# A change to a kernel

A Trainium2 kernel in raw Bass. Each change is traced through the code before it is run; then its result is given, and at the end why.

## The inputs

From the reference program:

~~~python
kernel_name = 'mk_flamingo_gated_d1_seqx_r8_6d6b5d'
~~~

The reference program's inputs, by name, type and shape:

~~~text
x: float32 [4, 256, 256]
ctx_1024: float32 [4, 256, 128]
g_xattn: float32 [1]
g_ffn: float32 [1]
L0_xattn_Wq: float32 [128, 128]
L0_xattn_bq: float32 [128]
L0_xattn_Wk: float32 [128, 128]
L0_xattn_bk: float32 [128]
L0_ffn_rw1: float32 [256, 128]
L0_ffn_rw2: float32 [128, 8]
L0_ffn_w1: float32 [8, 256, 1024]
L0_ffn_b1: float32 [8, 1024]
L0_ffn_w2: float32 [8, 1024, 256]
L0_ffn_b2: float32 [8, 256]
~~~

## The kernel

This version passes the check below. Parts that the changes do not touch are left out, as marked.

~~~python
import concourse.bass as bass
from concourse import mybir
from contextlib import ExitStack
P = 128
B, L, D = 4, 256, 256
C = 128
TOK = B * L
T = TOK // P
N_EXP, HID, TOPK = 8, 1024, 2
DC = D // P
HC = HID // P
RH = 128
EPS = 1e-5
BLOCKS = (TOPK * TOK + N_EXP + N_EXP * (P - 1)) // P
SLOTS = 1 << (BLOCKS * P - 1).bit_length()
ROWS_X = 1 + TOK + N_EXP
ZERO_TOKEN = 1 + TOK
SECOND = 2 * TOK
ROWS_Y = SECOND + TOK + 1
SKIP = 8 * TOK
QPE = 4
QUARTERS = QPE * N_EXP
QW = D * HID // P // 2
RING = 6
BIG = 1e30
C_ID, C_UP, C_IOTA = 0, P, 2 * P
C_DESC = 3 * P
C_LT = C_DESC + N_EXP
C_THR = C_LT + N_EXP * N_EXP
C_BLK = C_THR + N_EXP + 1
C_TOK = C_BLK + BLOCKS
C_DUM = C_TOK + T
C_ALL = C_DUM + 1
def flamingo_moe_kernel(nc, x, ctx_in, g_x, g_f, Wq, bq, Wk, bk, rw1, rw2, w1, b1, w2, b2, consts, out):
    F32, F16, BF16, I32 = mybir.dt.float32, mybir.dt.float16, mybir.dt.bfloat16, mybir.dt.int32
    ALU = mybir.AluOpType
    ACT = mybir.ActivationFunctionType
    X = mybir.AxisListType.X
    ctx = ExitStack()
    with ctx:
        def sb(name, shape, dt):
            return ctx.enter_context(nc.sbuf_tensor(name, shape, dt))
        def sem(name):
            return ctx.enter_context(nc.semaphore(name))
        x_table = nc.dram_tensor("x_table", [ROWS_X, 2 * D], F16, kind="Internal").ap()
        y_table = nc.dram_tensor("y_table", [ROWS_Y, D], F32, kind="Internal").ap()
        w_hi = sb("w_hi", [P, QUARTERS, QW], F16)
        w_lo = sb("w_lo", [P, QUARTERS, QW], BF16)
        w1_hi, w1_lo = [w[:, :, :].rearrange("p (e q) n -> p e q n", q=QPE) for w in (w_hi, w_lo)]
        w2_hi, w2_lo = [w[:, :, :].rearrange("p (e j q) (c n) -> p e j (q c) n", j=2, q=2, n=D) for w in (w_hi, w_lo)]
        stage = sb("stage", [P, RING, QW], F32)
        w1_words = [w[:, :, :].bitcast(mybir.dt.int32).rearrange("p (e q) n -> p e (q n)", q=QPE) for w in (w_hi, w_lo)]
        w1f = stage[:, 0:4, :].rearrange("p (u h) n -> p u h n", u=2)
        w1f_hi = [w1f[:, u, 0, :].bitcast(F16).rearrange("p (d n) -> p d n", d=DC) for u in range(2)]
        w1f_lo = [w1f[:, u, 1, :].bitcast(BF16).rearrange("p (d n) -> p d n", d=DC) for u in range(2)]
        y_in = stage[:, :, :].rearrange("p a (b n) -> p (a b) n", n=D)
        cst = sb("cst", [P, C_ALL], F32)
        xs = sb("xs", [P, T, D], F32)
        lnx = sb("lnx", [P, T, D], F32)
        cf = sb("cf", [P, T, C], F32)
        cfT = sb("cfT", [P, TOK], F32)
        qT = sb("qT", [P, TOK], F32)
        kT = sb("kT", [P, TOK], F32)
        prob = sb("prob", [P, 2, 2, L], F32)
# ... lines 65 to 80 left out
        tg = sb("tg", [P, 2], F32)
# ... lines 82 to 86 left out
        rinv = sb("rinv", [P, T], F32)
        ident16 = sb("ident16", [P, P], F16)
        identb = sb("identb", [P, P], BF16)
        upper16 = sb("upper16", [P, P], F16)
        ones16 = sb("ones16", [P, P], F16)
        iota16 = sb("iota16", [P, P], F16)
        col0 = sb("col0", [P, P], F16)
        te = [P, T, N_EXP]
        tmp = cf[:, :, :].rearrange("p t n -> p (t n)")
        TE = T * N_EXP
        lg2 = tmp[:, 0:TE].rearrange("p (t e) -> p t e", t=T)
        sc = tmp[:, TE:2 * TE].rearrange("p (t e) -> p t e", t=T)
        slotb = tmp[:, 2 * TE:3 * TE].rearrange("p (t e) -> p t e", t=T)
        sprod = tmp[:, 3 * TE:5 * TE].rearrange("p (k t e) -> p k t e", k=TOPK, t=T)
        dcat = tmp[:, 5 * TE:7 * TE].rearrange("p (k t e) -> p k t e", k=TOPK, t=T)
        ebge = tmp[:, 7 * TE:7 * TE + BLOCKS * N_EXP].rearrange("p (b e) -> p b e", b=BLOCKS)
        dlg = sb("dlg", te, F32)
        elg = sb("elg", te, F32)
        top = sb("top", [P, TOPK, T], F32)
        pick = sb("pick", [P, TOPK, T], F32)
        E16 = sb("E16", [P, TOPK, T, N_EXP], F16)
        M16 = sb("M16", [P, 2 * T - 1, N_EXP], F16)
        tot = sb("tot", [P, TOPK, N_EXP], F32)
        nexp = sb("nexp", [P, N_EXP], F32)
        ge = sb("ge", [P, N_EXP, N_EXP + 1], F32)
# ... lines 112 to 119 left out
        blk_f = sb("blk_f", [P, TOPK * T], F32)
        r_f = sb("r_f", [P, TOPK * T], F32)
        scol = sb("scol", [P, 1], F32)
        dumb = sb("dumb", [P, BLOCKS], F16)
        oh = lnT[:, :, :, :].rearrange("p a b n -> p (a b n)").bitcast(F16)
        ohb = oh[:, 0:TOPK * T * BLOCKS].rearrange("p (k n) -> p k n", n=BLOCKS)
        ohr = prob[:, :, :, :].rearrange("p a b n -> p (a b n)").bitcast(F16).rearrange(
            "p (k n) -> p k n", n=P)
        ebf = sb("ebf", [P, BLOCKS], F32)
        eb = sb("eb", [P, BLOCKS], I32)
        gidx = sb("gidx", [P, BLOCKS], I32)
        yidx = sb("yidx", [P, BLOCKS], I32)
        yt1 = sb("yt1", [P, BLOCKS], F32)
        yt2 = sb("yt2", [P, BLOCKS], F32)
        gcol = sb("gcol", [P, 2], I32)
        ycol = sb("ycol", [P, 2], I32)
        held = sb("held", [P, 1], F32)
        warm = sb("warm", [P, 1], F32)
        z = sb("z", [P, T], F32)
        wk = sb("wk", [P, TOPK, T], F32)
        act_f = sb("act_f", [P, TOPK, N_EXP], F32)
        cat = sb("cat", [P, T, 2 * N_EXP], F32)
        catT = kT[0:2 * N_EXP, :]
        xg = probT[:, :, :, :].rearrange("p a b n -> p (a b n)").bitcast(F16).rearrange(
            "p (u n) -> p u n", u=4)
        xT = cfT[:, 0:2 * D].bitcast(F16).rearrange("p (u n) -> p u n", u=2)
        lnx_flat = lnx[:, :, :].rearrange("p t n -> p (t n)")
        hidden = [lnx_flat[:, 0:HID], lnx_flat[:, HID:2 * HID]]
# ... lines 148 to 153 left out
        bank = [ctx.enter_context(nc.psum_tensor(f"bank{i}", [P, 512], F32)) for i in range(8)]
# ... lines 155 to 168 left out
        tg_ready = sem("tg_ready")
        tr_w, tr_ctx = sem("tr_w"), sem("tr_ctx")
        wT_ready, ctxT_a, ctxT_v = sem("wT_ready"), sem("ctxT_a"), sem("ctxT_v")
        q_done, k_done, q_ready, k_ready = sem("q_done"), sem("k_done"), sem("q_ready"), sem("k_ready")
        energy, max_ready, exp_ready, prob_ready = sem("energy"), sem("max_ready"), sem("exp_ready"), sem("prob_ready")
        tr_ln, lnT_ready, tr_p, probT_ready = sem("tr_ln"), sem("lnT_ready"), sem("tr_p"), sem("probT_ready")
        mixed, x2_ready, xn_ready = sem("mixed"), sem("x2_ready"), sem("xn_ready")
        tr_xn, xnT_ready, rh_done, rh_ready, logits = sem("tr_xn"), sem("xnT_ready"), sem("rh_done"), sem("rh_ready"), sem("logits")
        split_ready, table_sent = sem("split_ready"), [sem("table_sent0"), sem("table_sent1")]
        choice_ready, counted, onehot_ready, codes_done, index_ready = [
            sem(n) for n in ("choice_ready", "counted", "onehot_ready", "codes_done", "index_ready")]
        dlg_ready, elg_ready = sem("dlg_ready"), sem("elg_ready")
        w1_fetched = sem("w1_fetched")
        gcol_ready, ycol_ready = sem("gcol_ready"), sem("ycol_ready")
        gathered = [sem("gathered0"), sem("gathered1")]
        scattered = [sem("scattered0"), sem("scattered1")]
        tr_x, xT_ready, h_done, gelu_done, h_ready, y_done, y_ready = [
            sem(n) for n in ("tr_x", "xT_ready", "h_done", "gelu_done", "h_ready", "y_done", "y_ready")]
        tr_cat, catT_ready, in_cb, const_done, out_ready, out_sent = [
            sem(n) for n in ("tr_cat", "catT_ready", "in_cb", "const_done", "out_ready", "out_sent")]
        in_y = [sem(f"in_y{q}") for q in range(T // 2)]
        DVE_QUARTERS = (3, 7, 11, 15, 18, 27, 29, 30, 31)
        def by_dve(q):
            return q in DVE_QUARTERS
        def low_done(q):
            mine = [k for k in range(q + 1) if by_dve(k) == by_dve(q)]
            return (lo_dve if by_dve(q) else lo_pool), len(mine)
        JN = BLOCKS // 2
        block = ctx.enter_context(nc.Block())
        @block.sync
        def _(sp):
            sp.dma_start(cst[:, :], consts).then_inc(in_cst, 16)
            sp.dma_start(cf[:, :, :], ctx_in.rearrange("b (j p) c -> p (b j) c", p=P)).then_inc(in_ctx, 16)
            sp.dma_start(b1r, b1.rearrange("e (c p) -> (e c) p", p=P)).then_inc(in_bias, 16)
            sp.dma_start(cb[N_EXP:2 * N_EXP, :], b2).then_inc(in_bias, 16)
            sp.dma_start(xs[:, :, :], x.rearrange("b (j p) n -> p (b j) n", p=P)).then_inc(in_x, 16)
            sp.dma_start(rw1_s[:, :, :], rw1.rearrange("(d p) n -> p d n", p=P)).then_inc(in_router, 16)
            sp.dma_start(rw2_s[:, :], rw2).then_inc(in_router, 16)
            for q in range(QUARTERS):
                if q >= RING:
                    sp.wait_ge(hi_ready, q - RING + 1)
                    sp.wait_ge(*low_done(q - RING))
                e, half = q // QPE, q % 2
                if q % QPE < 2:
                    src = w1[e, P * half:P * half + P, :]
                    dst = stage[:, q % RING, :]
                else:
                    src = w2[e, HID // 2 * half:HID // 2 * (half + 1), :].rearrange("(c p) n -> p c n", p=P)
                    dst = stage[:, q % RING, :].rearrange("p (c n) -> p c n", n=D)
                sp.dma_start(dst, src).then_inc(in_w[q % RING], 16)
            for u in range(2):
                sp.wait_ge(scattered[u], 16 * JN)
            sp.dma_start(cb[0:N_EXP, :], y_table[ZERO_TOKEN:ZERO_TOKEN + N_EXP, :]).then_inc(in_cb, 16)
            for q in range(T // 2):
                for k in range(TOPK):
                    r0 = 1 + k * SECOND + 2 * q * P
                    sp.dma_start(y_in[:, k * T + 2 * q:k * T + 2 * q + 2, :],
                                 y_table[r0:r0 + 2 * P, :].rearrange("(t p) n -> p t n", p=P)
                                 ).then_inc(in_y[q], 16)
            for q in range(T // 2):
                sp.wait_ge(out_ready, 2 * q + 2)
                sp.dma_start(out.rearrange("b (j p) n -> p (b j) n", p=P)[:, 2 * q:2 * q + 2, :],
                             y_in[:, 2 * q:2 * q + 2, :]).then_inc(out_sent, 16)
            sp.wait_ge(out_sent, 16 * (T // 2))
        @block.gpsimd
        def _(pool):
            def lows(a, b):
                for q in range(a, b):
                    if by_dve(q):
                        continue
                    pool.wait_ge(hi_ready, q + 1)
                    nc.gpsimd.tensor_tensor(out=w_lo[:, q, :], in0=stage[:, q % RING, :], in1=w_hi[:, q, :],
                                            op=ALU.subtract).then_inc(lo_pool, 1)
            wait = pool.wait_ge
            def hold():
                nc.gpsimd.tensor_tensor(out=held[:, :], in0=cst[:, 0:1], in1=cst[:, 0:1], op=ALU.add)
            def gather(j, u):
                nc.gpsimd.tensor_copy(gcol[:, u:u + 1], gidx[:, bass.ds(2 * j + u, 1)]).then_inc(gcol_ready, 1)
                wait(gcol_ready, 2 * j + u + 1)
                hold()
                nc.gpsimd.indirect_dma_start(
                    out=xg[:, u, :], out_offset=None, in_=x_table,
                    in_offset=bass.IndirectOffsetOnAxis(ap=gcol[:, u:u + 1], axis=0)).then_inc(gathered[u], 16)
            def scatter(j, u):
                nc.gpsimd.tensor_copy(ycol[:, u:u + 1], yidx[:, bass.ds(2 * j + u, 1)]).then_inc(ycol_ready, 1)
                wait(ycol_ready, 2 * j + u + 1)
                wait(y_ready, 2 * j + u + 1)
                hold()
                nc.gpsimd.indirect_dma_start(
                    out=y_table, out_offset=bass.IndirectOffsetOnAxis(ap=ycol[:, u:u + 1], axis=0),
                    in_=ysb[:, u, :], in_offset=None, bounds_check=ROWS_Y - 1,
                    oob_is_err=False).then_inc(scattered[u], 16)
            lows(0, QUARTERS - QPE - 2)
            pool.wait_ge(index_ready, 1)
            pool.wait_ge(in_cst, 16)
            pool.wait_ge(zero_sent, 32)
            for u in range(2):
                pool.wait_ge(table_sent[u], 32)
            for u in range(2):
                gather(0, u)
            def pair(j, first=False, last=False):
                if not last:
                    for u in range(2):
                        if first:
                            lows(QUARTERS - QPE - 2 + 2 * u, QUARTERS - QPE + u * QPE)
                        wait(tr_x, 2 * j + u + 1)
                        wait(gathered[u], 16 * (j + 1))
                        gather(j + 1, u)
                if first:
                    wait(index_ready, 2)
                else:
                    if not isinstance(j, int) or j > 1:
                        wait(scattered[1], 16 * (j - 1))
                    scatter(j - 1, 1)
                    wait(scattered[0], 16 * j)
                scatter(j, 0)
            pair(0, first=True)
            pair(1)
            with pool.Fori(2, JN - 1) as j:
                pair(j)
            pair(JN - 1, last=True)
            wait(scattered[1], 16 * (JN - 1))
            scatter(JN - 1, 1)
        @block.scalar
        def _(act):
# ... lines 294 to 296 left out
            act.dma_start(bqk[:, 1:2], bk.rearrange("(p a) -> p a", a=1)).then_inc(in_wqk, 16)
            act.dma_start(gate[:, 0:1], g_x.rearrange("(o a) -> o a", a=1).broadcast_to([P, 1])).then_inc(in_gate, 16)
            act.dma_start(gate[:, 1:2], g_f.rearrange("(o a) -> o a", a=1).broadcast_to([P, 1])).then_inc(in_gate, 16)
            def high(a, b):
                for q in range(a, b):
                    act.wait_ge(in_w[q % RING], 16 * (q // RING + 1))
                    nc.scalar.activation(w_hi[:, q, :], stage[:, q % RING, :], ACT.Copy).then_inc(hi_ready, 1)
            def stds(n):
                act.wait_ge(var_ready, n)
                nc.scalar.activation(rstd[:, :], rstd[:, :], ACT.Sqrt).then_inc(std_ready, 1)
            act.wait_ge(zero_ready, 1)
            act.dma_start(x_table[0:1, :], zrow[0:1, :]).then_inc(zero_sent, 16)
            act.dma_start(x_table[ZERO_TOKEN:ROWS_X, :], zrow).then_inc(zero_sent, 16)
            nc.scalar.activation(warm[0:1, :], zrow[0:1, 0:1], ACT.Sqrt)
            act.wait_ge(tr_ctx, 2)
# ... lines 312 to 320 left out
            act.wait_ge(in_gate, 32)
            nc.scalar.activation(tg[:, :], gate[:, :], ACT.Tanh).then_inc(tg_ready, 1)
            e_bank = [1, 2, 0, 7]
            def exps(b):
                act.wait_ge(max_ready, b + 1)
                if b >= 2:
                    act.wait_ge(tr_p, b - 1)
                for j in range(2):
                    nc.scalar.activation(prob[:, b % 2, j, :], bank[e_bank[b]][:, L * j:L * j + L], ACT.Exp,
                                         bias=nmax[:, 2 * b + j:2 * b + j + 1],
                                         accum_out=rsum[:, 2 * b + j:2 * b + j + 1]).then_inc(exp_ready, 1)
            def probT_copy(b):
                act.wait_ge(tr_p, b + 1)
                if b >= 2:
                    act.wait_ge(mixed, b - 1)
                nc.scalar.activation(probT[:, b % 2, :, :], bank[e_bank[b]][:, :].rearrange("p (c n) -> p c n", c=2),
                                     ACT.Copy).then_inc(probT_ready, 1)
# ... lines 338 to 353 left out
            def xnT_copy(b):
                act.wait_ge(tr_xn, b + 1)
                if b >= 2:
                    act.wait_ge(rh_done, b - 1)
                nc.scalar.activation(xnT[:, b % 2, :, :], bank[e_bank[b]][:, :].rearrange("p (c n) -> p c n", c=2),
                                     ACT.Copy).then_inc(xnT_ready, 1)
            def router_gelu(b):
                act.wait_ge(rh_done, b + 1)
                if b >= 2:
                    act.wait_ge(logits, b - 1)
                nc.scalar.activation(rh[:, b % 2, :], bank[3 + b][:, 0:L], ACT.Gelu).then_inc(rh_ready, 1)
            def send(b):
                act.wait_ge(split_ready, b + 1)
                act.dma_start(x_table[1 + L * b:1 + L * b + L, :].rearrange("(j p) n -> p j n", p=P),
                              split[b][:, :, :]).then_inc(table_sent[b % 2], 16)
            xnT_copy(0)
            xnT_copy(1)
            router_gelu(0)
            high(16, 17)
            xnT_copy(2)
            router_gelu(1)
            high(17, 18)
            xnT_copy(3)
            high(18, 19)
            router_gelu(2)
            send(0)
            send(1)
            router_gelu(3)
            send(2)
            send(3)
            high(19, 25)
            act.wait_ge(dlg_ready, 1)
            nc.scalar.activation(elg[:, :, :], dlg[:, :, :], ACT.Exp).then_inc(elg_ready, 1)
            high(25, QUARTERS)
            nc.scalar.activation(warm[:, :], tg[:, 0:1], ACT.Gelu)
            act.wait_ge(index_ready, 1)
            def gelus(j, u):
                i = 2 * j + u
                e = act.value_load(eb[0:1, bass.ds(i, 1)], min_val=0, max_val=N_EXP - 1)
                if not isinstance(j, int) or j:
                    act.wait_ge(h_ready, 4 * i - 4)
                for half in range(2):
                    act.wait_ge(h_done, 2 * i + half + 1)
                    for c in range(4):
                        cc = 4 * half + c
                        last = nc.scalar.activation(hidden[u][:, cc * P:cc * P + P],
                                                    bank[(0 if u == 0 else 6) + half][:, c * P:c * P + P],
                                                    ACT.Gelu, bias=b1T[:, bass.ds(e * HC + cc, 1)])
                    last.then_inc(gelu_done, 1)
# ... lines 403 to 408 left out
        def _(dve):
            steps = [0]
            def step(ins):
                steps[0] += 1
                ins.then_inc(v_step, 1)
                dve.wait_ge(v_step, steps[0])
            def low(q):
                dve.wait_ge(hi_ready, q + 1)
                nc.vector.tensor_tensor(out=w_lo[:, q, :], in0=stage[:, q % RING, :], in1=w_hi[:, q, :],
                                        op=ALU.subtract).then_inc(lo_dve, 1)
            def stats(t0, t1):
                for t in range(t0, t1):
                    last = nc.vector.bn_stats(bns[:, t, :], xs[:, t, :])
                return last
            def aggregates(t0, t1, last):
                step(last)
                for t in range(t0, t1):
                    last = nc.vector.bn_aggr(mv[:, t, :], bns[:, t, :])
                step(last)
            def variances():
                nc.vector.tensor_scalar(rstd[:, :], mv[:, :, 1], EPS, None, ALU.add).then_inc(var_ready, 1)
            def inverse(n):
                dve.wait_ge(std_ready, n)
                step(nc.vector.reciprocal(rstd[:, :], rstd[:, :]))
            def normalise(t0, t1, ready):
                for t in range(t0, t1):
                    nc.vector.tensor_scalar(lnx[:, t, :], xs[:, t, :], mv[:, t, 0:1], rstd[:, t:t + 1],
                                            ALU.subtract, ALU.mult).then_inc(ready, 1)
            nc.vector.memset(zrow, 0.0).then_inc(zero_ready, 1)
            dve.wait_ge(tr_w, 1)
# ... lines 439 to 446 left out
            for h in range(2):
                dve.wait_ge(k_done, h + 1)
                nc.vector.tensor_scalar(kT[:, 512 * h:512 * h + 512], bank[5 + h][:, :], bqk[:, 1:2], None,
                                        ALU.add).then_inc(k_ready, 1)
            e_bank = [1, 2, 0, 7]
            def maxima(b):
                dve.wait_ge(energy, b + 1)
                nc.vector.tensor_reduce(out=nmax[:, 2 * b:2 * b + 2],
                                        in_=bank[e_bank[b]][:, :].rearrange("p (j n) -> p j n", j=2),
                                        axis=X, op=ALU.max, negate=True).then_inc(max_ready, 1)
            def probs(b):
                dve.wait_ge(exp_ready, 2 * b + 2)
                step(nc.vector.reciprocal(rinv[:, 2 * b:2 * b + 2], rsum[:, 2 * b:2 * b + 2]))
                for j in range(2):
                    last = nc.vector.tensor_scalar(prob[:, b % 2, j, :], prob[:, b % 2, j, :],
                                                   rinv[:, 2 * b + j:2 * b + j + 1], None, ALU.mult)
                last.then_inc(prob_ready, 1)
            def lnT_copy(b):
                dve.wait_ge(tr_ln, b + 1)
                if b >= 2:
                    dve.wait_ge(mixed, b - 1)
                nc.vector.tensor_copy(lnT[:, b % 2, :, :], bank[3 + b][:, :].rearrange("p (c n) -> p c n", c=2)
                                      ).then_inc(lnT_ready, 1)
            def residual(b):
                dve.wait_ge(mixed, b + 1)
                if b == 0:
                    dve.wait_ge(tg_ready, 1)
                nc.vector.scalar_tensor_tensor(out=xs[:, 2 * b:2 * b + 2, :],
                                               in0=bank[3 + b][:, :].rearrange("p (j n) -> p j n", j=2),
                                               scalar=tg[:, 0:1], in1=xs[:, 2 * b:2 * b + 2, :],
                                               op0=ALU.mult, op1=ALU.add).then_inc(x2_ready, 1)
            def stats_of(b):
                dve.wait_ge(x2_ready, b + 1)
                return stats(2 * b, 2 * b + 2)
# ... lines 481 to 512 left out
            for b in range(B):
# ... lines 514 to 518 left out
                nc.vector.tensor_tensor(out=lo_p, in0=lnx[:, 2 * b:2 * b + 2, :], in1=hi_p,
                                        op=ALU.subtract).then_inc(split_ready, 1)
                if b == 0:
                    low(15)
# ... lines 523 to 530 left out
            low(18)
            def e_bc(ap):
                return ap.unsqueeze(1).broadcast_to(te)
            def t_bc(ap):
                return ap.unsqueeze(2).broadcast_to(te)
            dve.wait_ge(logits, B)
# ... lines 537 to 547 left out
            nc.vector.tensor_tensor(out=M16[:, T - 1:2 * T - 1, :], in0=E16[:, 0, :, :], in1=E16[:, 1, :, :],
                                    op=ALU.add).then_inc(choice_ready, 1)
            nc.vector.tensor_tensor(out=dlg[:, :, :], in0=lg, in1=t_bc(top[:, 0, :]),
                                    op=ALU.subtract).then_inc(dlg_ready, 1)
            dve.wait_ge(counted, 1)
            step(nc.vector.tensor_reduce(out=nexp[:, :], in_=bank[2][:, 2 * P:2 * P + T * N_EXP].rearrange(
# ... lines 554 to 591 left out
            step(nc.vector.tensor_reduce(out=ebf[:, :], in_=ebge, axis=X, op=ALU.add))
            nc.vector.tensor_scalar(eb[:, :], ebf[:, :], float(N_EXP - 1), None, ALU.min)
            dve.wait_ge(codes_done, 1)
            code = bank[0][:, 0:BLOCKS]
            nc.vector.tensor_copy(gidx[:, :], code).then_inc(index_ready, 1)
            nc.vector.tensor_reduce(out=tot[:, :, :],
                                         in_=bank[2][:, P:2 * P].rearrange("p (k t e) -> p k e t", k=TOPK, t=T),
                                         axis=X, op=ALU.add)
            step(nc.vector.tensor_scalar(yt1[:, :], code, 0.0, float(SKIP), ALU.is_equal, ALU.mult))
            step(nc.vector.tensor_tensor(out=yt2[:, :], in0=yt1[:, :], in1=code, op=ALU.add))
            step(nc.vector.tensor_scalar(yt1[:, :], bank[0][:, BLOCKS:2 * BLOCKS], 0.0, float(SECOND),
                                         ALU.is_gt, ALU.mult))
            nc.vector.tensor_tensor(out=yidx[:, :], in0=yt1[:, :], in1=yt2[:, :], op=ALU.add).then_inc(index_ready, 1)
            dve.wait_ge(elg_ready, 1)
            step(nc.vector.tensor_reduce(out=z[:, :], in_=elg[:, :, :], axis=X, op=ALU.add))
            step(nc.vector.reciprocal(z[:, :], z[:, :]))
            step(nc.vector.tensor_tensor(out=sp2, in0=e2,
                                         in1=elg[:, :, :].rearrange("p t e -> p (t e)").unsqueeze(1).broadcast_to(kte),
                                         op=ALU.mult))
            step(nc.vector.tensor_reduce(out=wk[:, :, :], in_=sprod, axis=X, op=ALU.add))
            step(nc.vector.scalar_tensor_tensor(out=wk[:, :, :], in0=wk[:, :, :], scalar=tg[:, 1:2],
                                                in1=z[:, :].unsqueeze(1).broadcast_to([P, TOPK, T]),
                                                op0=ALU.mult, op1=ALU.mult))
            step(nc.vector.tensor_scalar(act_f[:, :, :], tot[:, :, :], 0.0, None, ALU.is_gt))
            for k in range(TOPK):
                step(nc.vector.tensor_tensor(out=dcat[:, k, :, :], in0=e_bc(act_f[:, k, :]), in1=E16[:, k, :, :],
                                             op=ALU.subtract))
                step(nc.vector.tensor_tensor(out=dcat[:, k, :, :], in0=dcat[:, k, :, :], in1=t_bc(wk[:, k, :]),
                                             op=ALU.mult))
                step(nc.vector.tensor_tensor(out=sprod[:, k, :, :], in0=e_bc(act_f[:, k, :]), in1=t_bc(wk[:, k, :]),
                                             op=ALU.mult))
            nc.vector.tensor_tensor(out=cat[:, :, 0:N_EXP], in0=dcat[:, 0, :, :], in1=dcat[:, 1, :, :], op=ALU.add)
            step(nc.vector.tensor_tensor(out=cat[:, :, N_EXP:2 * N_EXP], in0=sprod[:, 0, :, :], in1=sprod[:, 1, :, :],
                                         op=ALU.add))
            def xT_copy(j, u):
                i = 2 * j + u
                dve.wait_ge(tr_x, i + 1)
                if not isinstance(j, int) or j:
                    dve.wait_ge(h_done, 2 * i - 2)
                nc.vector.tensor_copy(xT[:, u, :].bitcast(I32),
                                      bank[2 + u][:, 0:D].bitcast(I32)).then_inc(xT_ready, 1)
            def hidden_split(j, u, half):
                i = 2 * j + u
                if half == 0 and (not isinstance(j, int) or j):
                    dve.wait_ge(y_done, i - 1)
                dve.wait_ge(gelu_done, 2 * i + half + 1)
                hs = hidden[u][:, 512 * half:512 * half + 512].rearrange("p (c n) -> p c n", n=P)
                hh, hl = h_hi[:, u, 4 * half:4 * half + 4, :], h_lo[:, u, 4 * half:4 * half + 4, :]
                nc.vector.tensor_copy(hh, hs).then_inc(h_ready, 1)
                dve.wait_ge(h_ready, 4 * i + 2 * half + 1)
                nc.vector.tensor_tensor(out=hl, in0=hs, in1=hh, op=ALU.subtract).then_inc(h_ready, 1)
            def y_copy(j, u):
                i = 2 * j + u
                dve.wait_ge(y_done, i + 1)
                if not isinstance(j, int) or j:
                    dve.wait_ge(scattered[u], 16 * j)
                nc.vector.tensor_copy(ysb[:, u, :], bank[4 + u][:, 0:D]).then_inc(y_ready, 1)
            def fetch_w1(i, u):
                e = dve.value_load(eb[0:1, bass.ds(i, 1)], min_val=0, max_val=N_EXP - 1)
                if not isinstance(i, int) or i > 3:
                    dve.wait_ge(h_done, 2 * i - 2)
                for h in range(2):
                    nc.vector.tensor_copy(w1f[:, u, h, :].bitcast(I32).unsqueeze(1),
                                          w1_words[h][:, bass.ds(e, 1), 0:QW]).then_inc(w1_fetched, 1)
            xT_copy(0, 0)
            low(27)
            xT_copy(0, 1)
            low(29)
            low(30)
            low(31)
            hidden_split(0, 0, 0)
            xT_copy(1, 0)
            hidden_split(0, 0, 1)
            dve.wait_ge(*low_done(QUARTERS - 1))
            dve.wait_ge(*low_done(QUARTERS - QPE))
            fetch_w1(2, 0)
            hidden_split(0, 1, 0)
            y_copy(0, 0)
            def pair(j, last=False):
                xT_copy(j, 1)
                hidden_split(j - 1, 1, 1)
                fetch_w1(2 * j + 1, 1)
                hidden_split(j, 0, 0)
                y_copy(j - 1, 1)
                if not last:
                    xT_copy(j + 1, 0)
                hidden_split(j, 0, 1)
                if not last:
                    fetch_w1(2 * j + 2, 0)
                hidden_split(j, 1, 0)
                y_copy(j, 0)
            with dve.Fori(1, JN - 1) as j:
                pair(j)
            pair(JN - 1, last=True)
            hidden_split(JN - 1, 1, 1)
            y_copy(JN - 1, 1)
            dve.wait_ge(tr_cat, 1)
            for half in range(2):
                nc.vector.tensor_copy(catT[:, 512 * half:512 * half + 512],
                                      bank[half][0:2 * N_EXP, :]).then_inc(catT_ready, 1)
            for q in range(T // 2):
# ... lines 693 to 699 left out
                for t in (2 * q, 2 * q + 1):
                    nc.vector.scalar_tensor_tensor(
                        out=y_in[:, t, :], in0=y_in[:, T + t, :], scalar=wk[:, 1, t:t + 1],
                        in1=y_in[:, t, :], op0=ALU.mult, op1=ALU.add).then_inc(out_ready, 1)
        @block.tensor
        def _(pe):
# ... lines 706 to 717 left out
            pe.wait_ge(in_bias, 32)
            tr(bank[7][:, 0:HC * N_EXP], b1r, cst[0:HC * N_EXP, C_ID:C_ID + HC * N_EXP]).then_inc(tr_w, 1)
            pe.wait_ge(wT_ready, 1)
            for h in range(2):
                if h == 0:
                    pe.wait_ge(ctxT_v, 1)
                else:
                    pe.wait_ge(ctxT_a, 1)
                mm(bank[3 + h][:, :], wqkT[:, 0, :], cfT[:, 512 * h:512 * h + 512], start=True, stop=True).then_inc(q_done, 1)
                mm(bank[5 + h][:, :], wqkT[:, 1, :], cfT[:, 512 * h:512 * h + 512], start=True, stop=True).then_inc(k_done, 1)
            def energies(b):
                pe.wait_ge(q_ready, b // 2 + 1)
                pe.wait_ge(k_ready, b // 2 + 1)
                if b == 3:
                    pe.wait_ge(wT_ready, 2)
                for j in range(2):
                    last = mm(bank[e_bank[b]][:, L * j:L * j + L], qT[:, L * b + P * j:L * b + P * j + P],
                              kT[:, L * b:L * b + L], start=True, stop=True)
                last.then_inc(energy, 1)
            def lnT_tr(b):
                pe.wait_ge(ln_ready, 2 * b + 2)
                pe.wait_ge(q_ready, 2)
                pe.wait_ge(k_ready, 2)
                for c in range(2):
                    for j in range(2):
                        last = tr(bank[3 + b][:, L * c + P * j:L * c + P * j + P], lnx[:, 2 * b + j, P * c:P * c + P], ident)
                last.then_inc(tr_ln, 1)
            def probT_tr(b):
                pe.wait_ge(prob_ready, b + 1)
                for c in range(2):
                    for j in range(2):
                        last = tr(bank[e_bank[b]][:, L * c + P * j:L * c + P * j + P], prob[:, b % 2, j, P * c:P * c + P], ident)
                last.then_inc(tr_p, 1)
            def mix(b):
                pe.wait_ge(lnT_ready, b + 1)
                pe.wait_ge(probT_ready, b + 1)
                for j in range(2):
                    for c in range(2):
                        last = mm(bank[3 + b][:, L * j:L * j + L], lnT[:, b % 2, c, P * j:P * j + P],
                                  probT[:, b % 2, c, :], start=(c == 0), stop=(c == 1))
                last.then_inc(mixed, 1)
# ... lines 759 to 773 left out
            def xnT_tr(b):
                pe.wait_ge(xn_ready, 2 * b + 2)
                for c in range(2):
                    for j in range(2):
                        last = tr(bank[e_bank[b]][:, L * c + P * j:L * c + P * j + P], lnx[:, 2 * b + j, P * c:P * c + P], ident)
                last.then_inc(tr_xn, 1)
            def router_hidden(b):
                pe.wait_ge(xnT_ready, b + 1)
                pe.wait_ge(x2_ready, b + 1)
                for c in range(DC):
                    last = mm(bank[3 + b][:, 0:L], rw1_s[:, c, :], xnT[:, b % 2, c, :], start=(c == 0), stop=(c == DC - 1))
                last.then_inc(rh_done, 1)
            def router_logits(b):
                pe.wait_ge(rh_ready, b + 1)
                for j in range(2):
                    t = 2 * b + j
                    last = mm(bank[1][:, t * N_EXP:(t + 1) * N_EXP], rh[:, b % 2, P * j:P * j + P], rw2_s[:, :],
                              start=True, stop=True)
                last.then_inc(logits, 1)
# ... lines 793 to 815 left out
            pe.wait_ge(onehot_ready, 1)
            mm(bank[0][:, 0:BLOCKS], col0[:, :], dumb[:, :], start=True, stop=False)
            for kt in range(TOPK * T):
                pe.wait_ge(onehot_ready, kt + 1)
                mm(bank[0][:, 0:BLOCKS], ohr[:, kt, :], ohb[:, kt, :], start=False, stop=(kt == TOPK * T - 1))
            for kt in range(T, TOPK * T):
                last = mm(bank[0][:, BLOCKS:2 * BLOCKS], ohr[:, kt, :], ohb[:, kt, :], start=(kt == T),
                          stop=(kt == TOPK * T - 1))
            last.then_inc(codes_done, 1)
            pe.wait_ge(index_ready, 2)
            def tokens_tr(j, u):
                pe.wait_ge(gathered[u], 16 * (j + 1))
                for c in range(2 * DC):
                    if c < DC:
                        last = tr(bank[2 + u][:, :].bitcast(F16)[:, P * c:P * c + P], xg[:, u, P * c:P * c + P], ident16[:, :])
                    else:
                        last = tr(bank[2 + u][:, :].bitcast(BF16)[:, P * c:P * c + P],
                                  xg[:, u, P * c:P * c + P].bitcast(BF16), identb[:, :])
                last.then_inc(tr_x, 1)
            def expert_of(i):
                return pe.value_load(eb[0:1, bass.ds(i, 1)], min_val=0, max_val=N_EXP - 1)
            experts = [pe.alloc_register(f"expert_{n}") for n in ("before", "even")]
            def load_experts(j):
                for k, r in enumerate(experts):
                    pe.load(r, eb[0:1, bass.ds(2 * j - 1 + k, 1)])
            def up(i, u, e, c):
                if c == 0:
                    pe.wait_ge(xT_ready, i + 1)
                    if e is None:
                        pe.wait_ge(w1_fetched, 2 * i - 2)
                xh = xT[:, u, 0:D].rearrange("p (d n) -> p d n", d=DC)
                xl = xT[:, u, D:2 * D].bitcast(BF16).rearrange("p (d n) -> p d n", d=DC)
                o = bank[(0 if u == 0 else 6) + c // 4][:, (c % 4) * P:(c % 4 + 1) * P]
                cs = slice(c * P, (c + 1) * P)
                for d in range(DC):
                    if e is None:
                        wh, wl = w1f_hi[u][:, d, cs], w1f_lo[u][:, d, cs]
                    else:
                        wh, wl = w1_hi[:, bass.ds(e, 1), d, cs], w1_lo[:, bass.ds(e, 1), d, cs]
                    mm(o, wh, xh[:, d, :], start=(d == 0), stop=False)
                    mm(o, wh, xl[:, d, :], start=False, stop=False)
                    last = mm(o, wl, xh[:, d, :], start=False, stop=(d == DC - 1))
                if c % 4 == 3:
                    last.then_inc(h_done, 1)
            def down(i, u, e, c):
                if c % 4 == 0:
                    pe.wait_ge(h_ready, 4 * i + c // 2 + 2)
                o = bank[4 + u][:, 0:D]
                mm(o, h_hi[:, u, c, :], w2_hi[:, bass.ds(e, 1), 1, c, :], start=(c == 0), stop=False)
                mm(o, h_hi[:, u, c, :], w2_lo[:, bass.ds(e, 1), 1, c, :], start=False, stop=False)
                last = mm(o, h_lo[:, u, c, :], w2_hi[:, bass.ds(e, 1), 1, c, :], start=False, stop=(c == HC - 1))
                if c == HC - 1:
                    last.then_inc(y_done, 1)
            tokens_tr(0, 0)
            pe.wait_ge(*low_done(QPE - 1))
            pe.wait_ge(*low_done(QPE - 2))
            tokens_tr(0, 1)
            for c in range(HC):
                up(0, 0, 0, c)
            pe.wait_ge(*low_done(2 * QPE - 1))
            pe.wait_ge(*low_done(2 * QPE - 2))
            tokens_tr(1, 0)
            e1 = expert_of(1)
            for c in range(HC):
                up(1, 1, e1, c)
                down(0, 0, 0, c)
            pe.wait_ge(*low_done(QUARTERS - 1))
            pe.wait_ge(*low_done(QUARTERS - QPE))
            def pair(j, last=False):
                i = 2 * j
                ea, eb_ = [pe.snap(r, min_val=0, max_val=N_EXP - 1) for r in experts]
                tokens_tr(j, 1)
                for c in range(HC):
                    up(i, 0, None, c)
                    down(i - 1, 1, ea, c)
                if not last:
                    load_experts(j + 1)
                    tokens_tr(j + 1, 0)
                for c in range(HC):
                    up(i + 1, 1, None, c)
                    down(i, 0, eb_, c)
            load_experts(1)
            with pe.Fori(1, JN - 1) as j:
                pair(j)
            pair(JN - 1, last=True)
            el = expert_of(BLOCKS - 1)
            def residual_to(q):
                mm(bank[(2, 3, 6, 7)[q]][:, :], ident, xs[:, 2 * q:2 * q + 2, :].rearrange("p t n -> p (t n)"),
                   start=True, stop=False)
            residual_to(0)
            for c in range(HC):
# ... lines 907 to 921 left out
_INS = ['x', 'ctx_1024', 'g_xattn', 'g_ffn', 'L0_xattn_Wq', 'L0_xattn_bq', 'L0_xattn_Wk', 'L0_xattn_bk',
# ... lines 923 to 938 left out
def kernel(**inputs):
# ... lines 940 to 945 left out
    for name in _INS:
        a = _np.ascontiguousarray(inputs[name])
        arrays[f"in_{name}"] = a
        args.append(nc.dram_tensor(f"in_{name}", a.shape, _mybir.dt.from_np(a.dtype), kind="ExternalInput").ap())
    a = shape_constants()
    arrays["in_consts"] = a
    args.append(nc.dram_tensor("in_consts", a.shape, _mybir.dt.from_np(a.dtype), kind="ExternalInput").ap())
    args.append(nc.dram_tensor("out_0", (B, L, D), _mybir.dt.float32, kind="ExternalOutput").ap())
# ... lines 954 to 957 left out
~~~

## The check

Each version is built for the chip and then run in the instruction-level simulator with its race detector on. The run must end, and the outputs must be finite and agree with the reference within bounds. A version can fail by a data race, a semaphore race, a deadlock, NaN or inf, wrong values, a read of memory that it has not written, or a refusal by the build. The simulator fills memory that was never written with NaN and refuses most reads of bytes that still belong to an earlier tile.

## Change 1, to the kernel above

~~~diff
--- before.py
+++ after.py
@@ -50,7 +50,8 @@
         w2_hi, w2_lo = [w[:, :, :].rearrange("p (e j q) (c n) -> p e j (q c) n", j=2, q=2, n=D) for w in (w_hi, w_lo)]
         stage = sb("stage", [P, RING, QW], F32)
         w1_words = [w[:, :, :].bitcast(mybir.dt.int32).rearrange("p (e q) n -> p e (q n)", q=QPE) for w in (w_hi, w_lo)]
-        w1f = stage[:, 0:4, :].rearrange("p (u h) n -> p u h n", u=2)
+        FETCH_SLOT = QUARTERS % RING
+        w1f = stage[:, FETCH_SLOT:FETCH_SLOT + 4, :].rearrange("p (u h) n -> p u h n", u=2)
         w1f_hi = [w1f[:, u, 0, :].bitcast(F16).rearrange("p (d n) -> p d n", d=DC) for u in range(2)]
         w1f_lo = [w1f[:, u, 1, :].bitcast(BF16).rearrange("p (d n) -> p d n", d=DC) for u in range(2)]
         y_in = stage[:, :, :].rearrange("p a (b n) -> p (a b) n", n=D)
@@ -97,8 +98,8 @@
         lg2 = tmp[:, 0:TE].rearrange("p (t e) -> p t e", t=T)
         sc = tmp[:, TE:2 * TE].rearrange("p (t e) -> p t e", t=T)
         slotb = tmp[:, 2 * TE:3 * TE].rearrange("p (t e) -> p t e", t=T)
-        sprod = tmp[:, 3 * TE:5 * TE].rearrange("p (k t e) -> p k t e", k=TOPK, t=T)
-        dcat = tmp[:, 5 * TE:7 * TE].rearrange("p (k t e) -> p k t e", k=TOPK, t=T)
+        sprod = qT[:, 2 * L - 4 * TE:2 * L - 2 * TE].rearrange("p (k t e) -> p k t e", k=TOPK, t=T)
+        dcat = qT[:, 2 * L - 2 * TE:2 * L].rearrange("p (k t e) -> p k t e", k=TOPK, t=T)
         ebge = tmp[:, 7 * TE:7 * TE + BLOCKS * N_EXP].rearrange("p (b e) -> p b e", b=BLOCKS)
         dlg = sb("dlg", te, F32)
         elg = sb("elg", te, F32)
@@ -131,7 +132,7 @@
         yidx = sb("yidx", [P, BLOCKS], I32)
         yt1 = sb("yt1", [P, BLOCKS], F32)
         yt2 = sb("yt2", [P, BLOCKS], F32)
-        gcol = sb("gcol", [P, 2], I32)
+        gcol = sb("gcol", [P, 4], I32)
         ycol = sb("ycol", [P, 2], I32)
         held = sb("held", [P, 1], F32)
         warm = sb("warm", [P, 1], F32)
@@ -187,13 +188,19 @@
         tr_cat, catT_ready, in_cb, const_done, out_ready, out_sent = [
             sem(n) for n in ("tr_cat", "catT_ready", "in_cb", "const_done", "out_ready", "out_sent")]
         in_y = [sem(f"in_y{q}") for q in range(T // 2)]
-        DVE_QUARTERS = (3, 7, 11, 15, 18, 27, 29, 30, 31)
+        DVE_QUARTERS = (3, 7, 11, 15, 18, 27, 28, 29, 30)
+        LATE = 25
         def by_dve(q):
             return q in DVE_QUARTERS
         def low_done(q):
             mine = [k for k in range(q + 1) if by_dve(k) == by_dve(q)]
             return (lo_dve if by_dve(q) else lo_pool), len(mine)
+        def wait_weights(engine, q):
+            for dve in (False, True):
+                engine.wait_ge(*low_done(max(k for k in range(q + 1) if by_dve(k) == dve)))
         JN = BLOCKS // 2
+        def xg_slot(j, u):
+            return 2 + u if isinstance(j, int) and j == 1 else u
         block = ctx.enter_context(nc.Block())
         @block.sync
         def _(sp):
@@ -243,12 +250,13 @@
             def hold():
                 nc.gpsimd.tensor_tensor(out=held[:, :], in0=cst[:, 0:1], in1=cst[:, 0:1], op=ALU.add)
             def gather(j, u):
-                nc.gpsimd.tensor_copy(gcol[:, u:u + 1], gidx[:, bass.ds(2 * j + u, 1)]).then_inc(gcol_ready, 1)
+                s = xg_slot(j, u)
+                nc.gpsimd.tensor_copy(gcol[:, s:s + 1], gidx[:, bass.ds(2 * j + u, 1)]).then_inc(gcol_ready, 1)
                 wait(gcol_ready, 2 * j + u + 1)
                 hold()
                 nc.gpsimd.indirect_dma_start(
-                    out=xg[:, u, :], out_offset=None, in_=x_table,
-                    in_offset=bass.IndirectOffsetOnAxis(ap=gcol[:, u:u + 1], axis=0)).then_inc(gathered[u], 16)
+                    out=xg[:, s, :], out_offset=None, in_=x_table,
+                    in_offset=bass.IndirectOffsetOnAxis(ap=gcol[:, s:s + 1], axis=0)).then_inc(gathered[u], 16)
             def scatter(j, u):
                 nc.gpsimd.tensor_copy(ycol[:, u:u + 1], yidx[:, bass.ds(2 * j + u, 1)]).then_inc(ycol_ready, 1)
                 wait(ycol_ready, 2 * j + u + 1)
@@ -258,19 +266,19 @@
                     out=y_table, out_offset=bass.IndirectOffsetOnAxis(ap=ycol[:, u:u + 1], axis=0),
                     in_=ysb[:, u, :], in_offset=None, bounds_check=ROWS_Y - 1,
                     oob_is_err=False).then_inc(scattered[u], 16)
-            lows(0, QUARTERS - QPE - 2)
+            lows(0, LATE)
             pool.wait_ge(index_ready, 1)
             pool.wait_ge(in_cst, 16)
             pool.wait_ge(zero_sent, 32)
             for u in range(2):
                 pool.wait_ge(table_sent[u], 32)
-            for u in range(2):
-                gather(0, u)
+            for j in range(2):
+                for u in range(2):
+                    gather(j, u)
+            lows(LATE, QUARTERS)
             def pair(j, first=False, last=False):
-                if not last:
+                if not first and not last:
                     for u in range(2):
-                        if first:
-                            lows(QUARTERS - QPE - 2 + 2 * u, QUARTERS - QPE + u * QPE)
                         wait(tr_x, 2 * j + u + 1)
                         wait(gathered[u], 16 * (j + 1))
                         gather(j + 1, u)
@@ -381,10 +389,10 @@
             router_gelu(3)
             send(2)
             send(3)
-            high(19, 25)
+            high(19, 28)
             act.wait_ge(dlg_ready, 1)
             nc.scalar.activation(elg[:, :, :], dlg[:, :, :], ACT.Exp).then_inc(elg_ready, 1)
-            high(25, QUARTERS)
+            high(28, QUARTERS)
             nc.scalar.activation(warm[:, :], tg[:, 0:1], ACT.Gelu)
             act.wait_ge(index_ready, 1)
             def gelus(j, u):
@@ -602,27 +610,6 @@
             step(nc.vector.tensor_scalar(yt1[:, :], bank[0][:, BLOCKS:2 * BLOCKS], 0.0, float(SECOND),
                                          ALU.is_gt, ALU.mult))
             nc.vector.tensor_tensor(out=yidx[:, :], in0=yt1[:, :], in1=yt2[:, :], op=ALU.add).then_inc(index_ready, 1)
-            dve.wait_ge(elg_ready, 1)
-            step(nc.vector.tensor_reduce(out=z[:, :], in_=elg[:, :, :], axis=X, op=ALU.add))
-            step(nc.vector.reciprocal(z[:, :], z[:, :]))
-            step(nc.vector.tensor_tensor(out=sp2, in0=e2,
-                                         in1=elg[:, :, :].rearrange("p t e -> p (t e)").unsqueeze(1).broadcast_to(kte),
-                                         op=ALU.mult))
-            step(nc.vector.tensor_reduce(out=wk[:, :, :], in_=sprod, axis=X, op=ALU.add))
-            step(nc.vector.scalar_tensor_tensor(out=wk[:, :, :], in0=wk[:, :, :], scalar=tg[:, 1:2],
-                                                in1=z[:, :].unsqueeze(1).broadcast_to([P, TOPK, T]),
-                                                op0=ALU.mult, op1=ALU.mult))
-            step(nc.vector.tensor_scalar(act_f[:, :, :], tot[:, :, :], 0.0, None, ALU.is_gt))
-            for k in range(TOPK):
-                step(nc.vector.tensor_tensor(out=dcat[:, k, :, :], in0=e_bc(act_f[:, k, :]), in1=E16[:, k, :, :],
-                                             op=ALU.subtract))
-                step(nc.vector.tensor_tensor(out=dcat[:, k, :, :], in0=dcat[:, k, :, :], in1=t_bc(wk[:, k, :]),
-                                             op=ALU.mult))
-                step(nc.vector.tensor_tensor(out=sprod[:, k, :, :], in0=e_bc(act_f[:, k, :]), in1=t_bc(wk[:, k, :]),
-                                             op=ALU.mult))
-            nc.vector.tensor_tensor(out=cat[:, :, 0:N_EXP], in0=dcat[:, 0, :, :], in1=dcat[:, 1, :, :], op=ALU.add)
-            step(nc.vector.tensor_tensor(out=cat[:, :, N_EXP:2 * N_EXP], in0=sprod[:, 0, :, :], in1=sprod[:, 1, :, :],
-                                         op=ALU.add))
             def xT_copy(j, u):
                 i = 2 * j + u
                 dve.wait_ge(tr_x, i + 1)
@@ -653,19 +640,39 @@
                 for h in range(2):
                     nc.vector.tensor_copy(w1f[:, u, h, :].bitcast(I32).unsqueeze(1),
                                           w1_words[h][:, bass.ds(e, 1), 0:QW]).then_inc(w1_fetched, 1)
+            low(27)
+            low(28)
+            low(29)
             xT_copy(0, 0)
-            low(27)
             xT_copy(0, 1)
-            low(29)
             low(30)
-            low(31)
+            dve.wait_ge(elg_ready, 1)
+            step(nc.vector.tensor_reduce(out=z[:, :], in_=elg[:, :, :], axis=X, op=ALU.add))
+            step(nc.vector.reciprocal(z[:, :], z[:, :]))
+            step(nc.vector.tensor_tensor(out=sp2, in0=e2,
+                                         in1=elg[:, :, :].rearrange("p t e -> p (t e)").unsqueeze(1).broadcast_to(kte),
+                                         op=ALU.mult))
+            step(nc.vector.tensor_reduce(out=wk[:, :, :], in_=sprod, axis=X, op=ALU.add))
+            step(nc.vector.scalar_tensor_tensor(out=wk[:, :, :], in0=wk[:, :, :], scalar=tg[:, 1:2],
+                                                in1=z[:, :].unsqueeze(1).broadcast_to([P, TOPK, T]),
+                                                op0=ALU.mult, op1=ALU.mult))
             hidden_split(0, 0, 0)
             xT_copy(1, 0)
             hidden_split(0, 0, 1)
-            dve.wait_ge(*low_done(QUARTERS - 1))
-            dve.wait_ge(*low_done(QUARTERS - QPE))
+            wait_weights(dve, QUARTERS - 5)
             fetch_w1(2, 0)
             hidden_split(0, 1, 0)
+            step(nc.vector.tensor_scalar(act_f[:, :, :], tot[:, :, :], 0.0, None, ALU.is_gt))
+            for k in range(TOPK):
+                step(nc.vector.tensor_tensor(out=dcat[:, k, :, :], in0=e_bc(act_f[:, k, :]), in1=E16[:, k, :, :],
+                                             op=ALU.subtract))
+                step(nc.vector.tensor_tensor(out=dcat[:, k, :, :], in0=dcat[:, k, :, :], in1=t_bc(wk[:, k, :]),
+                                             op=ALU.mult))
+                step(nc.vector.tensor_tensor(out=sprod[:, k, :, :], in0=e_bc(act_f[:, k, :]), in1=t_bc(wk[:, k, :]),
+                                             op=ALU.mult))
+            nc.vector.tensor_tensor(out=cat[:, :, 0:N_EXP], in0=dcat[:, 0, :, :], in1=dcat[:, 1, :, :], op=ALU.add)
+            step(nc.vector.tensor_tensor(out=cat[:, :, N_EXP:2 * N_EXP], in0=sprod[:, 0, :, :], in1=sprod[:, 1, :, :],
+                                         op=ALU.add))
             y_copy(0, 0)
             def pair(j, last=False):
                 xT_copy(j, 1)
@@ -680,7 +687,10 @@
                     fetch_w1(2 * j + 2, 0)
                 hidden_split(j, 1, 0)
                 y_copy(j, 0)
-            with dve.Fori(1, JN - 1) as j:
+            dve.wait_ge(*low_done(QUARTERS - 3))
+            pair(1)
+            wait_weights(dve, QUARTERS - 1)
+            with dve.Fori(2, JN - 1) as j:
                 pair(j)
             pair(JN - 1, last=True)
             hidden_split(JN - 1, 1, 1)
@@ -824,13 +834,14 @@
             last.then_inc(codes_done, 1)
             pe.wait_ge(index_ready, 2)
             def tokens_tr(j, u):
+                s = xg_slot(j, u)
                 pe.wait_ge(gathered[u], 16 * (j + 1))
                 for c in range(2 * DC):
                     if c < DC:
-                        last = tr(bank[2 + u][:, :].bitcast(F16)[:, P * c:P * c + P], xg[:, u, P * c:P * c + P], ident16[:, :])
+                        last = tr(bank[2 + u][:, :].bitcast(F16)[:, P * c:P * c + P], xg[:, s, P * c:P * c + P], ident16[:, :])
                     else:
                         last = tr(bank[2 + u][:, :].bitcast(BF16)[:, P * c:P * c + P],
-                                  xg[:, u, P * c:P * c + P].bitcast(BF16), identb[:, :])
+                                  xg[:, s, P * c:P * c + P].bitcast(BF16), identb[:, :])
                 last.then_inc(tr_x, 1)
             def expert_of(i):
                 return pe.value_load(eb[0:1, bass.ds(i, 1)], min_val=0, max_val=N_EXP - 1)
@@ -867,20 +878,17 @@
                 if c == HC - 1:
                     last.then_inc(y_done, 1)
             tokens_tr(0, 0)
-            pe.wait_ge(*low_done(QPE - 1))
-            pe.wait_ge(*low_done(QPE - 2))
+            wait_weights(pe, QPE - 1)
             tokens_tr(0, 1)
             for c in range(HC):
                 up(0, 0, 0, c)
-            pe.wait_ge(*low_done(2 * QPE - 1))
-            pe.wait_ge(*low_done(2 * QPE - 2))
+            wait_weights(pe, 2 * QPE - 1)
             tokens_tr(1, 0)
             e1 = expert_of(1)
             for c in range(HC):
                 up(1, 1, e1, c)
                 down(0, 0, 0, c)
-            pe.wait_ge(*low_done(QUARTERS - 1))
-            pe.wait_ge(*low_done(QUARTERS - QPE))
+            wait_weights(pe, 4 * QPE - 1)
             def pair(j, last=False):
                 i = 2 * j
                 ea, eb_ = [pe.snap(r, min_val=0, max_val=N_EXP - 1) for r in experts]
@@ -895,7 +903,9 @@
                     up(i + 1, 1, None, c)
                     down(i, 0, eb_, c)
             load_experts(1)
-            with pe.Fori(1, JN - 1) as j:
+            pair(1)
+            wait_weights(pe, QUARTERS - 1)
+            with pe.Fori(2, JN - 1) as j:
                 pair(j)
             pair(JN - 1, last=True)
             el = expert_of(BLOCKS - 1)
~~~

### Trace

1. Hunks in order.
 - `w1f` moves from `stage` slots 0–3 to slots 2–5 (`FETCH_SLOT = 32 % 6 = 2`).
 - `sprod` and `dcat` move from `cf` to `qT[:, 256:384]` and `qT[:, 384:512]` (TE = 64).
 - `gcol` grows to 4 columns.
 - `DVE_QUARTERS` swaps 31 for 28. `LATE = 25`, `wait_weights` and `xg_slot` are new.
 - `gather` uses slot s of `xg` and `gcol`. Pool runs quarters 0–24, then all four gathers, then 25–31. `pair(0)` no longer gathers.
 - ACT runs quarters up to 27 before the `elg` Exp.
 - DVE delays the `z`, `wk`, `dcat` and `cat` work, moves its lows, and peels `pair(1)`.
 - PE reads `xg` slot s, uses `wait_weights`, and peels `pair(1)`.

2. Constants. BLOCKS = 3072/128 = 24, JN = 12, QUARTERS = 32, QW = 1024. `xg` views `probT` (1024 fp32, 2048 fp16) as four slots of 512 = 2·D, so slots 2 and 3 exist. Growth is 8 bytes per partition.

3. Does `w1f` in slots 2–5 collide with staging? The last quarters there are 26, 27, 28 and 29; 30 and 31 land in slots 0 and 1. `fetch_w1(2, 0)` writes slots 2 and 3 after `wait_weights(dve, 27)`, which takes pool quarter 26 and DVE quarter 27. Each low waited `hi_ready` at q + 1, so ACT's reads and the load are finished too. `fetch_w1(3, 1)` writes slots 4 and 5 after `low_done(29)`, that is `lo_dve` ≥ 8 (3, 7, 11, 15, 18, 27, 28, 29). Those two waits close the slot question.

4. `fetch_w1(3, 1)` now has an integer i = 3, so `i > 3` is false and the `h_done` ≥ 4 wait vanishes. Is that a lost guard? Block 1 multiplies straight from `w1_hi` (`up(1, 1, e1, c)`), so `w1f[:, 1]` has no earlier matmul reader. The next fetch, i = 4, does wait for `h_done` ≥ 6. Nothing is lost there.

5. Are weights read before they are split? Every expert owns dummy rows in `BLOCKS`, which suggests block i has expert ≤ i; the computation of `ebge` is left out. Under that, `pair(1)` on PE reads w2 of experts ≤ 1 and ≤ 2, below quarter 12, and PE waits for quarters up to 15. Fetches 3 and 4 read quarters ≤ 17, behind DVE's wait on 26 and 27. Later trips wait for pool quarter 31 and DVE quarter 30. The counts agree.

6. Can the queues lock? The load of q = 27 needs low 21, and q = 30 needs low 24; pool does both before `index_ready`. ACT's `high(19, 28)` therefore ends without DVE's index work, except for low 18, which DVE issues before waiting on `logits`. The load of q = 31 needs low 25, which pool does after `index_ready` and four gathers; no gather waits on PE. DVE's `low(30)` needs only q = 30. Exp on `elg` follows quarter 27, and DVE waits for it after `low(30)`. No cycle appears.

7. Slots of `xg`. `gather(1, 0)` and `gather(1, 1)` write slots 2 and 3. `tokens_tr(1, 0)` reads slot 2, and the peeled `tokens_tr(1, 1)` gets an integer 1 and reads slot 3. `gather(2, 0)` writes slot 0 after `tr_x` ≥ 3, past `tokens_tr(0, 0)`; `gather(2, 1)` writes slot 1 after `tr_x` ≥ 4. A loop j is not an integer and maps to u on both engines. The buffers are consistent; their completion counts remain to be checked.

8. Which increments can meet `pe.wait_ge(gathered[u], 16 * (j + 1))`? Before the change, pool ran `wait(gathered[u], 16 * (j + 1))` before `gather(j + 1, u)`, so gather 0 of each u had finished before gather 1 of the same u was issued. That wait is gone for j = 0: `pair(0)` now fails `if not first and not last`.
 Pool now issues `gather(0, 0)`, `gather(0, 1)`, `gather(1, 0)`, `gather(1, 1)`. Between them stand `wait(gcol_ready, …)`, which covers the copy into `gcol` but no gather, and `hold()`, a small add. Neither observes `gathered`.

9. Values for u = 0. `gather(0, 0)` gives +16 on `gathered[0]` for slot 0; `gather(1, 0)` gives +16 on the same semaphore for slot 2. `tokens_tr(0, 0)` waits for 16. Both transfers can be in flight then, so 16 can be made of increments from either. The Trainium skill's DMA page states that engines finish independently, and that two in-flight DMAs sharing a semaphore let the first one's wait pass before its data has landed; it asks for one semaphore per in-flight slot.
 Does sharing the pool queue restore order? The same page says DMAs through one engine and queue are not ordered in completion, and nothing orders them across the 16 engines. So the wait at 16 can be met by different increments, on u = 0 and on u = 1. The wait at 32 counts both transfers and is sound.

10. Is there a closing line elsewhere? The separate `xg` slots keep the writes apart but do not tell the counts apart. The first pool wait on `gathered[u]` is now in `pair(1)`, at 32, after both are issued. PE's own wait at 16 does not gate pool's `gather(1, u)`. By contrast, `scattered` keeps one transfer in flight per semaphore, through `wait(scattered[0], 16 * j)` and `wait(scattered[1], 16 * (j - 1))`. The suspicion stands. Its data side is PE transposing slot 0 before all rows have landed.

11. Remaining places. The definitions of `sp2`, `e2`, `h_hi`, `h_lo` and `ysb`, and hence any alias with `qT` or `cf`, are left out. `act_f` reads `tot`, written many stepped operations earlier. `tot` reads bank 2 before `xT_copy` on DVE, and PE writes bank 2 only after `index_ready` ≥ 2, whose producing instruction follows that reduce with completed steps between. `load_experts(2)` inside the peeled pair follows its `snap`, as in the loop body.

12. Weighing. The staging, slot and weight-count changes close. The fault met first is `gathered[u]`: with the pool wait removed, gathers 0 and 1 add to it unordered while PE waits for 16. It arises from the issue order itself, and a race detector should report the ambiguous wait. A data race on `xg` is the same fault seen from the data side. The forecast is a semaphore race.

Verdict before the run: it fails with a semaphore race (chance of passing: 14 in 100).

### Result

The version failed with a semaphore race.

~~~text
SemaphoreRace: PE (I-1686) waits for semaphore $162 gathered0 >= 16, which can be met by Pool (I-215) (incremented it to 16) and also by Pool (I-227) (incremented it to 32): on hardware the wait may pass after either.
~~~

## Trying a fix

Steps 8 and 9 found this fault: PE's `gathered0 >= 16` is the wait of `tokens_tr(0, 0)`, Pool (I-215) is `gather(0, 0)`, and Pool (I-227) is `gather(1, 0)`, whose increment reaches 32. The early gathers into slots 2 and 3 need their own semaphores for both u.

~~~diff
--- before.py
+++ after.py
@@ -182,5 +182,5 @@
         w1_fetched = sem("w1_fetched")
         gcol_ready, ycol_ready = sem("gcol_ready"), sem("ycol_ready")
-        gathered = [sem("gathered0"), sem("gathered1")]
+        gathered = [sem(f"gathered{n}") for n in range(4)]
         scattered = [sem("scattered0"), sem("scattered1")]
         tr_x, xT_ready, h_done, gelu_done, h_ready, y_done, y_ready = [
@@ -202,4 +202,8 @@
         def xg_slot(j, u):
             return 2 + u if isinstance(j, int) and j == 1 else u
+        def arrival(j, u):
+            if isinstance(j, int) and j < 2:
+                return gathered[xg_slot(j, u)], 16
+            return gathered[u], 16 * j
         block = ctx.enter_context(nc.Block())
         @block.sync
@@ -257,5 +261,5 @@
                 nc.gpsimd.indirect_dma_start(
                     out=xg[:, s, :], out_offset=None, in_=x_table,
-                    in_offset=bass.IndirectOffsetOnAxis(ap=gcol[:, s:s + 1], axis=0)).then_inc(gathered[u], 16)
+                    in_offset=bass.IndirectOffsetOnAxis(ap=gcol[:, s:s + 1], axis=0)).then_inc(gathered[s], 16)
             def scatter(j, u):
                 nc.gpsimd.tensor_copy(ycol[:, u:u + 1], yidx[:, bass.ds(2 * j + u, 1)]).then_inc(ycol_ready, 1)
@@ -281,5 +285,5 @@
                     for u in range(2):
                         wait(tr_x, 2 * j + u + 1)
-                        wait(gathered[u], 16 * (j + 1))
+                        wait(*arrival(j, u))
                         gather(j + 1, u)
                 if first:
@@ -836,5 +840,5 @@
             def tokens_tr(j, u):
                 s = xg_slot(j, u)
-                pe.wait_ge(gathered[u], 16 * (j + 1))
+                pe.wait_ge(*arrival(j, u))
                 for c in range(2 * DC):
                     if c < DC:
~~~

`gather(2, u)` is the next to add to `gathered[u]`, after `tr_x` >= 3 + u, hence after PE's wait at 16. Later gathers follow Pool's wait at 16 * j, and the last PE wait is 176 for eleven gathers. Two more semaphores are needed. The remaining risks are a left-out user of `gathered`, and a hidden fault in the moved `sprod` and `dcat`, whose possible aliases and the view `sp2` are not printed. They look smaller than the chance that the patch suffices. Chance of passing: 83 in 100.

The patched version passed the check.

The run confirms that the two waits for 16 are no longer ambiguous and that the recounted waits agree, up to 176. It tests the hunks only together, and the patched version was not run on a chip. The patch cures the fault: all four early gathers are still issued before any Pool wait on their arrival, and no part of the change is given up. The cost is two semaphores. No other printed place needs the same mend.

## Why change 1 failed

A wait for at least a count is safe from an increment that it did not count if that increment is ordered after the wait, or after the increments that the wait counted. Before the change, both orders held for `gather(1, u)`: Pool's `wait(tr_x, 2 * j + u + 1)` put it after PE's wait for 16, and Pool's `wait(gathered[u], 16 * (j + 1))` put it after the increments of `gather(0, u)`. The change removed both waits for j = 0, and either one alone would have kept the wait for 16 sound.

On hardware the result could be wrong: the Trainium skill's DMA page reports stale data read on trn2 under this pattern. This kernel's failing version was not run on a chip.

The trace in hindsight. The forecast of a semaphore race was right. Steps 8 to 10 decided it, and they hold.

Step 5 rests on a guess, expert ≤ i, since the lines computing `ebge` are left out; step 11 rests on left-out definitions such as those of `sp2` and `e2`. The patched version keeps the `stage` slots, `DVE_QUARTERS`, `qT` views, peeled pairs and `xg` slots, so its pass settles the doubts of steps 3 to 7 and 11 for the simulator and these inputs only. The data side named in step 12, an early read of `xg`, goes away with the same repair.

To carry over. When a change issues a second DMA ahead of the wait that followed the first, check whether both increment one semaphore: separate destination slots do not separate the counts. A wait for the first one's total can then be met by the second, unless the second's increments are ordered after that wait or after the first one's increments.
